# A change to a kernel

A Trainium2 kernel in raw Bass. Each change is traced through the code before it is run; then its result is given, and at the end why.

## The inputs

From the reference program:

~~~python
kernel_name = 'mk_early_fusion_d1_tok_img768_r4_edd465'
~~~

The reference program's inputs, by name, type and shape:

~~~text
x: float32 [32, 112, 112, 3]
txt: float32 [32, 32, 192]
L0_tok_gamma: float32 [3840]
L0_tok_beta: float32 [3840]
L0_tok_W: float32 [3840, 192]
L0_tok_b: float32 [192]
L0_attn_w_qkv: float32 [576, 192]
L0_attn_w_proj: float32 [192, 192]
L0_attn_b_proj: float32 [192]
L0_ffn_ln1_g: float32 [192]
L0_ffn_ln1_b: float32 [192]
L0_ffn_qkv_w: float32 [576, 192]
L0_ffn_proj_w: float32 [192, 192]
L0_ffn_proj_b: float32 [192]
L0_ffn_ln2_g: float32 [192]
L0_ffn_ln2_b: float32 [192]
L0_ffn_gate_w: float32 [8, 192]
L0_ffn_gate_b: float32 [8]
L0_ffn_w1: float32 [8, 768, 192]
L0_ffn_b1: float32 [8, 768]
L0_ffn_w2: float32 [8, 192, 768]
L0_ffn_b2: float32 [8, 192]
~~~

## The kernel

This version passes the check below. Parts that the changes do not touch are left out, as marked.

~~~python
from contextlib import ExitStack
import concourse.bass as bass
from concourse import mybir
ALU = mybir.AluOpType
ACT = mybir.ActivationFunctionType
AX = mybir.AxisListType
F32 = mybir.dt.float32
F16 = mybir.dt.float16
U32 = mybir.dt.uint32
I32 = mybir.dt.int32
IMAGES = 32
SIDE = 7
PATCHES = SIDE * SIDE
TEXT = 32
SEQ = PATCHES + TEXT
DIM = 192
KC = 96
CHUNKS = DIM // KC
HEADS = 12
HEAD = DIM // HEADS
ROWS = 4
GROUPS = HEADS // ROWS
SLOT = 32
PATCH = 16
CHANNELS = 3
CENTER = PATCH * PATCH * CHANNELS
HALO = 4 * PATCH * CHANNELS
FEATURES = CENTER + HALO
SHIFTS = 5
COPIED = SHIFTS * CENTER
CENTER_CHUNKS = CENTER // KC
FEATURE_CHUNKS = FEATURES // KC
PAIR = 2 * PATCHES
PAIRS = IMAGES // 2
BN = 6
EXPERTS = 8
TOP = 2
HIDDEN = 768
HIDDEN_CHUNKS = HIDDEN // 128
TOKENS = IMAGES * SEQ
TILE = 128
REGION = TOKENS + TILE
TILES = (TOP * TOKENS + EXPERTS * (TILE - 1)) // TILE
ROW = DIM + 2
NOWHERE = 1 << 20
LOGIT_AT, RANK_AT, MAX_AT = 200, 216, 224
BLOCKS = 2
ARRIVAL = (0, 3, 1, 4, 2)
BEHIND = PAIRS - 3 * BLOCKS
MOVE_BEHIND = BEHIND + 2
EARLY = IMAGES - 4
ATTN_LOADS = 16 * (3 * BLOCKS + 1)
EPS = 1e-5
CONSTS = 6
ROUTE_LOADS = 8
SLOTS = 4
W1_SIZE = 2 * CHUNKS * HIDDEN
W2_SIZE = 2 * HIDDEN_CHUNKS * DIM
LISTED = TILES + 1
A_SCALE = 16.0
MAX_SCALE = 4096.0
AV = 2 * HEAD + 1
W_SCALE = 256.0
PRODUCTS = ((0, 0), (0, 1), (1, 0))
HALVES = 2
PER_HALF = HIDDEN_CHUNKS // HALVES
COMBINE = 8
def build(nc, t):
    with ExitStack() as ctx:
        def sb(name, shape, dt=F32):
            return ctx.enter_context(nc.sbuf_tensor(name, shape, dt))
        def sem(name):
            return ctx.enter_context(nc.semaphore(name))
        stream = sb("stream", [SEQ, IMAGES, DIM])
# ... lines 75 to 107 left out
        with ExitStack() as embedding:
            def tmp(name, shape):
                return embedding.enter_context(nc.sbuf_tensor(name, shape, F32))
# ... lines 111 to 116 left out
            with nc.sbuf_tensor("w_scaled", [KC, SHIFTS, CENTER_CHUNKS, DIM], F32) as w_scaled:
# ... lines 118 to 127 left out
        with ExitStack() as attention:
            def tmp(name, shape, dt=F32):
                return attention.enter_context(nc.sbuf_tensor(name, shape, dt))
# ... lines 131 to 200 left out
        got = sb("got", [SEQ, 2, TOP, COMBINE, DIM])
        ps_s = ctx.enter_context(nc.psum_tensor("ps_s", [128, ROWS, 512], F32))
        ps_q = ctx.enter_context(nc.psum_tensor("ps_q", [128, 512], F32))
        ps_a = ctx.enter_context(nc.psum_tensor("ps_a", [128, 512], F32))
        ps_o = ctx.enter_context(nc.psum_tensor("ps_o", [128, 512], F32))
        ps_v = ctx.enter_context(nc.psum_tensor("ps_v", [128, 512], F32))
        consts = sem("consts")
        ident_zero = sem("ident_zero")
        mpad_zero = sem("mpad_zero")
        small_in = sem("small_in")
        w_in = sem("w_in")
        shift_in = [sem(f"shift_in{s}") for s in range(SHIFTS)]
        whole_scaled = sem("whole_scaled")
        finishing = sem("finishing")
        pix_in = [sem(f"pix_in{p}") for p in range(2)]
        pixT_in = [sem(f"pixT_in{p}") for p in range(2)]
        pix_used = sem("pix_used")
        attn_in = sem("attn_in")
        text_in = sem("text_in")
        scaled = sem("scaled")
        scaled_pool = sem("scaled_pool")
        folded = sem("folded")
        offset_step = sem("offset_step")
        sums_ps = sem("sums_ps")
        sums_out = sem("sums_out")
        emb_ps = sem("emb_ps")
        emb_raw = sem("emb_raw")
        dve_step = sem("dve_step")
        var_ready = sem("var_ready")
# ... lines 230 to 246 left out
        w_lo_ready = sem("w_lo_ready")
# ... lines 248 to 265 left out
        res_done = sem("res_done")
# ... lines 267 to 310 left out
        y_ps = sem("y_ps")
        y_added = sem("y_added")
        ys_ready = sem("ys_ready")
        ticked = sem("ticked")
        ys_out = [sem(f"ys_out{u}") for u in range(SLOTS)]
        got_in = [sem(f"got_in{p}") for p in range(2)]
        summed = sem("summed")
        summing = sem("summing")
        out_done = sem("out_done")
        block = ctx.enter_context(nc.Block())
        def pipeline(eng, step, lags, split=None):
            first, last = lags + lags % 2, IMAGES - 2
            for n in range(first):
                step(n, n % 2, n)
            begin = first // 2
            if split:
                with eng.Fori(begin, begin + EXPERTS) as pair:
                    step(pair * 2, 0, None)
                    split(pair - begin)
                    step(pair * 2 + 1, 1, None)
                begin += EXPERTS
            with eng.Fori(begin, last // 2) as pair:
                step(pair * 2, 0, None)
                step(pair * 2 + 1, 1, None)
            for n in range(last, IMAGES + lags):
                step(n, n % 2, n)
        def tiles(eng, step, table=None, most=()):
            each = len(most)
            bounded = "the tables hold experts below EXPERTS, and rows of their regions or of the padding"
            def body(quad, known):
                values = ()
                if each:
                    loaded = nc.values_load_multi_w_load_instructions(
                        table[0:1, bass.ds(quad * (SLOTS * each), (SLOTS + 1) * each)], engines=(eng.engine,),
                        min_val=0, max_val=max(most), skip_runtime_bounds_check_because=bounded)[1]
                    values = [x if most[i % each] == max(most) else
                              nc.s_assert_within(x, 0, most[i % each],
                                                 skip_runtime_bounds_check_because=bounded)
                              for i, x in enumerate(loaded)]
                for u in range(SLOTS):
                    step(quad * SLOTS + u, u, quad, None if known is None else known * SLOTS + u,
                         values[u * each:(u + 2) * each])
            body(0, 0)
            with eng.Fori(1, TILES // SLOTS - 1) as quad:
                body(quad, None)
            body(TILES // SLOTS - 1, TILES // SLOTS - 1)
        def runs(known, lag):
            return known is None or 0 <= known - lag < IMAGES
        def lag_of(block):
            return (3, 5)[block]
        by_tile = stream[0:PATCHES].rearrange("s (k i) d -> s k i d", i=2)
        def move(eng, k, second, moved, count=1):
            eng.wait_ge(emb_done, k + count)
            eng.dma_start(by_tile[:, bass.ds(k, count), second, :],
                          raw[second * PATCHES:(second + 1) * PATCHES, bass.ds(k, count), :]).then_inc(moved, 16)
        @block.sync
        def _(sp):
            sp.dma_start(gain[:, :], t["gain"]).then_inc(small_in, 16)
            sp.dma_start(shift[:, :], t["shift"]).then_inc(small_in, 16)
            sp.dma_start(b_row[:, :], t["tok_b"]).then_inc(small_in, 16)
            sp.dma_start(w_halo[:, :, :], t["w_halo"]).then_inc(w_in, 16)
            for s in ARRIVAL:
                sp.dma_start(w_center[:, s], t["w_center"][:, s]).then_inc(shift_in[s], 16)
            def load(k, p, known):
                if known is None or known >= 2:
                    sp.wait_ge(pix_used, k - 1)
                    sp.wait_ge(emb_ps, k - 1)
                sp.dma_start(pix[:, p, :], t["pix"][k]).then_inc(pix_in[p], 16)
                sp.dma_start(pixT[:, p, :, :], t["pixT"][k]).then_inc(pixT_in[p], 16)
# ... lines 380 to 393 left out
            for p in range(2):
                sp.wait_ge(emb_moved[p], 16 * (PAIRS - MOVE_BEHIND))
                sp.wait_ge(moved_late[p], 16 * MOVE_BEHIND // 2)
            sp.wait_ge(w_lo_ready, 3 * BLOCKS)
            def load_expert(e):
                sp.dma_start(w1_whole[:, :, :], t["e1"][e]).then_inc(whole_in, 16)
                sp.dma_start(w2_whole[:, :, :], t["e2"][e]).then_inc(whole_in, 16)
# ... lines 401 to 413 left out
            for p in range(2):
                sp.wait_ge(scattered[p], 16 * TOP * IMAGES // 2)
            sp.wait_ge(tables, 5)
            def fetch(j, u, quad, known, row):
                if known is None or known >= SLOTS:
                    sp.wait_ge(ys_out[u], quad * 16)
                sp.dma_start(picked[:, u, :], t["routed"][bass.ds(row[0], TILE), :]).then_inc(picked_in[u], 16)
            tiles(sp, fetch, row_i, (EXPERTS * REGION,))
            for u in range(SLOTS):
                sp.wait_ge(ys_out[u], 16 * TILES // SLOTS)
            for c in range(IMAGES // COMBINE):
                if c >= 2:
                    sp.wait_ge(summed, c - 1)
                for k in range(TOP):
                    sp.dma_start(got[:, c % 2, k], t["results"][k * TOKENS:(k + 1) * TOKENS, :]
                                 .rearrange("(b s) d -> s b d", s=SEQ)[:, c * COMBINE:(c + 1) * COMBINE, :])\
                        .then_inc(got_in[c % 2], 16)
            for c in range(IMAGES // COMBINE):
                sp.wait_ge(summed, c + 1)
                sp.dma_start(t["out"][c * COMBINE:(c + 1) * COMBINE].rearrange("b s d -> s b d"),
                             stream[:, c * COMBINE:(c + 1) * COMBINE, :]).then_inc(out_done, 16)
            sp.wait_ge(out_done, 16 * (IMAGES // COMBINE))
        @block.gpsimd
        def _(pool):
            nc.gpsimd.memset(ident[:, :], 0.0).then_inc(ident_zero, 1)
            nc.gpsimd.memset(ones[:, :], 1.0).then_inc(consts, 1)
            nc.gpsimd.memset(half[:, :], -0.5).then_inc(consts, 1)
            nc.gpsimd.memset(tick[:, :], 0.0).then_inc(ticked, 1)
            nc.gpsimd.memset(minus_one[:, :], -1.0).then_inc(consts, 1)
            nc.gpsimd.memset(eps[:, :], EPS).then_inc(consts, 1)
            pool.wait_ge(ident_zero, 1)
            nc.gpsimd.affine_select(out=ident[:, :], in_=ident[:, :], compare_op=ALU.not_equal, fill=1.0,
                                    base=0, pattern=[[-1, 128]], channel_multiplier=1).then_inc(consts, 1)
            nc.gpsimd.memset(mpad[:, :, :, :, :], 0.0).then_inc(mpad_zero, 1)
            nc.gpsimd.memset(values[:, :, :, HEAD:HEAD + 1], A_SCALE).then_inc(mpad_zero, 1)
            pool.wait_ge(small_in, 48)
            for s in (3, 4):
                pool.wait_ge(shift_in[s], 16)
                nc.gpsimd.tensor_tensor(w_scaled[:, s], w_center[:, s],
                                        gain[:, s * CENTER_CHUNKS:(s + 1) * CENTER_CHUNKS].unsqueeze(2)
                                        .to_broadcast([KC, CENTER_CHUNKS, DIM]), ALU.mult).then_inc(scaled_pool, 1)
            pool.wait_ge(scaled_pool, 2)
            nc.gpsimd.tensor_tensor(w_scaled[:, 3], w_scaled[:, 3], w_scaled[:, 4], ALU.add).then_inc(scaled_pool, 1)
            pool.wait_ge(w_in, 16)
            n = SHIFTS * CENTER_CHUNKS
            nc.gpsimd.tensor_tensor(w_fold[:, CENTER_CHUNKS:, :], w_halo[:, :, :],
                                    gain[:, n:n + 2].unsqueeze(2).to_broadcast([KC, 2, DIM]), ALU.mult)\
                .then_inc(scaled_pool, 1)
            pool.wait_ge(folded, 1)
            n = SHIFTS * CENTER_CHUNKS
            nc.gpsimd.tensor_tensor(w_halo[:, :, :], w_halo[:, :, :],
                                    shift[:, n:n + 2].unsqueeze(2).to_broadcast([KC, 2, DIM]), ALU.mult)\
                .then_inc(offset_step, 1)
            for s in range(SHIFTS):
                nc.gpsimd.tensor_tensor(w_center[:, s], w_center[:, s],
                                        shift[:, s * CENTER_CHUNKS:(s + 1) * CENTER_CHUNKS].unsqueeze(2)
                                        .to_broadcast([KC, CENTER_CHUNKS, DIM]), ALU.mult).then_inc(offset_step, 1)
            for i, (to, of) in enumerate(((0, 1), (2, 3), (0, 4), (0, 2))):
                pool.wait_ge(offset_step, 1 + SHIFTS + i)
                nc.gpsimd.tensor_tensor(w_center[:, to], w_center[:, to], w_center[:, of], ALU.add)\
                    .then_inc(offset_step, 1)
            beta, total = w_center[:, 0], w_center[:, 1]
            rest = CENTER_CHUNKS // 2
            for i, (beta_by, total_of, total_by) in enumerate((
                    (beta[:, rest:], w_fold[:, 0:rest], w_fold[:, rest:CENTER_CHUNKS]),
                    (beta[:, 2:4], total[:, 0:2], total[:, 2:4]),
                    (w_halo[:, :], total[:, 0:2], w_fold[:, CENTER_CHUNKS:]),
                    (beta[:, 1:2], total[:, 0:1], total[:, 1:2]))):
                pool.wait_ge(offset_step, 5 + SHIFTS + 2 * i)
                n = total_of.shape[1]
                nc.gpsimd.tensor_tensor(beta[:, 0:n], beta[:, 0:n], beta_by, ALU.add).then_inc(offset_step, 1)
                nc.gpsimd.tensor_tensor(total[:, 0:n], total_of, total_by, ALU.add).then_inc(offset_step, 1)
            def root_of_half(half_):
                at = slice(half_ * PAIRS // 2, (half_ + 1) * PAIRS // 2)
                pool.wait_ge(var_ready, half_ + 1)
                nc.gpsimd.tensor_tensor(stat[:, 7, at], stat[:, 6, at], half[0:PAIR, at], ALU.pow).then_inc(rstd_ready, 1)
            root_of_half(0)
            for b in range(BLOCKS):
                for i, (whole, parts) in enumerate(((w_qk, w_qk16), (w_v, w_v16), (w_p, w_p16))):
                    pool.wait_ge(w_hi_ready, 3 * b + i + 1)
                    nc.gpsimd.tensor_tensor(parts[:, b, 1], whole[:, b], parts[:, b, 0], ALU.subtract)\
                        .then_inc(w_lo_ready, 1)
            root_of_half(1)
            nc.gpsimd.memset(seen[:, :, :], 0.0).then_inc(consts, 1)
            tt = nc.gpsimd.tensor_tensor
            def then(instruction, count):
                instruction.then_inc(pool_step, 1)
                pool.wait_ge(pool_step, count)
            def norm(i, p, known):
                if known is None or known >= 2:
                    pool.wait_ge(xn_ready, i - 1)
                pool.wait_ge(stats_ready, i + 1)
                then(tt(veps[:, p], mv_x[:, p, 1:2], eps[0:SEQ, :], ALU.add), 3 * i + 1)
                then(tt(rstd[:, p], veps[:, p], half[0:SEQ, 0:1], ALU.pow), 3 * i + 2)
                then(tt(veps[:, p], mv_x[:, p, 0:1], rstd[:, p], ALU.mult), 3 * i + 3)
                tt(nmr[:, p], veps[:, p], minus_one[0:SEQ, :], ALU.mult).then_inc(norm_ready, 1)
            def low_part(block, i, p):
                pool.wait_ge(p_ready, i + block * IMAGES + 1)
                tt(p_lo[:, p], probs[:, :, :, :], p_hi[:, p], ALU.subtract).then_inc(p_lo_ready, 1)
            def step(n, p, known):
                if runs(known, 1):
                    low_part(0, n - 1, 1 - p)
                if runs(known, -1):
                    norm(n + 1, 1 - p, None if known is None else known + 1)
# ... lines 518 to 520 left out
            for first, last in ((0, EARLY), (EARLY, IMAGES)):
                pool.wait_ge(mv2_ready, last)
                n = slice(first, last)
                mean, var = mv2[:, n, 0], mv2[:, n, 1]
# ... lines 525 to 533 left out
            def root(i, p):
                pool.wait_ge(stats_t, i + IMAGES + 1)
                tt(veps_t[:, p], mv_t[:, p, 1:2], eps[0:SEQ, :], ALU.add).then_inc(root_t, 1)
                pool.wait_ge(root_t, 4 * i + 1)
                tt(rstd_s[:, p], veps_t[:, p], half[0:SEQ, 0:1], ALU.pow).then_inc(root_t, 1)
                pool.wait_ge(root_t, 4 * i + 2)
                tt(mr_s[:, p], mv_t[:, p, 0:1], rstd_s[:, p], ALU.mult).then_inc(root_t, 1)
                pool.wait_ge(root_t, 4 * i + 3)
            def keep(i, p):
                tt(nmr_t[:, i], mr_s[:, p], minus_one[0:SEQ, :], ALU.mult)
                tt(rstd_t[:, i], rstd_s[:, p], ones[0:SEQ, 0:1], ALU.mult).then_inc(kept, 1)
                tt(stream[:, i, :], stream[:, i, :], inner[:, i, :], ALU.add).then_inc(res_done, 1)
            def step(n, p, known):
                if runs(known, 1):
                    low_part(1, n - 1, 1 - p)
                if runs(known, 2):
                    root(n - 2, p)
                if runs(known, 5):
                    pool.wait_ge(slots_ready, n - 4)
                    pool.wait_ge(rows_filled, n - 4)
                if runs(known, 2):
                    tt(nmr_s[:, p], mr_s[:, p], minus_one[0:SEQ, :], ALU.mult).then_inc(root_t, 1)
                    keep(n - 2, p)
                if runs(known, 5):
                    for k in range(TOP):
                        nc.gpsimd.indirect_dma_start(
                            out=t["routed"], out_offset=bass.IndirectOffsetOnAxis(ap=slot[:, 1 - p, k:k + 1], axis=0),
                            in_=rows[:, 1 - p, k, :], in_offset=None).then_inc(scattered[1 - p], 16)
            pipeline(pool, step, 5)
            def send(j, u, quad, known, _):
                pool.wait_ge(ys_ready, j + 1)
                pool.wait_ge(ticked, j + 1)
                tt(tick[:, :], minus_one[0:1, :], eps[0:1, :], ALU.mult).then_inc(ticked, 1)
                nc.gpsimd.indirect_dma_start(
                    out=t["results"],
                    out_offset=bass.IndirectOffsetOnAxis(ap=picked[:, u, DIM + 1:DIM + 2].bitcast(U32), axis=0),
                    in_=ys[:, u, :], in_offset=None, bounds_check=TOP * TOKENS - 1, oob_is_err=False)\
                    .then_inc(ys_out[u], 16)
            tiles(pool, send)
        @block.scalar
        def _(act):
            act.dma_start(stream[PATCHES:SEQ, :, :], t["txt"]).then_inc(text_in, 16)
            act.dma_start(slot_rows[:, :], t["slot_rows"]).then_inc(attn_in, 16)
            act.wait_ge(folded, 1)
            for b in range(BLOCKS):
                act.dma_start(w_qk[:, b], t["qk"][b]).then_inc(attn_in, 16)
                act.dma_start(w_v[:, b], t["v"][b]).then_inc(attn_in, 16)
                act.dma_start(w_p[:, b], t["p"][b]).then_inc(attn_in, 16)
            def stage(k, p):
                act.wait_ge(emb_ps, k + 1)
                nc.scalar.copy(raw[:, k, :], (ps_q, ps_a)[p][0:PAIR, 0:DIM]).then_inc(emb_raw, 1)
# ... lines 585 to 589 left out
            nc.scalar.copy(bias_all[:, :], ps_v[0:PAIR, DIM:2 * DIM]).then_inc(sums_out, 1)
            act.wait_ge(attn_in, ATTN_LOADS)
            weights = [(b, whole, parts) for b in range(BLOCKS)
                       for whole, parts in ((w_qk, w_qk16), (w_v, w_v16), (w_p, w_p16))]
# ... lines 594 to 603 left out
            def normalize(block, i, p):
                if block == 0:
                    act.wait_ge(norm_ready, i + 1)
                    nc.scalar.activation(xn[:, p], stream[:, i, :], ACT.Identity,
                                         bias=nmr[:, p], scale=rstd[:, p]).then_inc(xn_ready, 1)
                    return
                nc.scalar.activation(xn[:, p], stream[:, i, :], ACT.Identity,
                                     bias=nmr2_b[:, i], scale=scale2_b[:, i]).then_inc(xn_ready, 1)
                nc.scalar.activation(inner[:, i, :], stream[:, i, :], ACT.Identity,
                                     bias=nmr_b[:, i], scale=rstd_b[:, i]).then_inc(inner_ready, 1)
            def step(block, n, p, known):
                base = block * IMAGES
                if block and known == lag_of(block):
                    act.wait_ge(norms_ready, 2)
                if runs(known, 0):
                    act.wait_ge(aT_ps, n + base + 1)
                    src = ps_a[0:KC, 0:CHUNKS * SEQ].rearrange("k (c s) -> k c s", c=CHUNKS)
                    if block == 0:
                        nc.scalar.copy(aT[:, p, 0], src).then_inc(aT_hi_ready, 1)
                    else:
                        for c in range(CHUNKS):
                            last = nc.scalar.activation(a32[:, c], src[:, c], ACT.Identity,
                                                        bias=affine[:, 0, 1, c:c + 1], scale=affine[:, 0, 0, c:c + 1])
                        last.then_inc(a32_ready, 1)
                if runs(known, 1):
                    act.wait_ge(st_ps, n + base)
                    scores = ps_s[0:SEQ, :, 0:GROUPS * SEQ].rearrange("k r (g q) -> k r g q", g=GROUPS)
                    nc.scalar.activation(p_hi[:, 1 - p], scores, ACT.Exp, scale=HEAD ** -0.5 / A_SCALE ** 2)
                if runs(known, 2):
                    act.wait_ge(oT_ps, n + base - 1)
                    nc.scalar.copy(oT[0:KC, 0], ps_o[0:KC, 0:CHUNKS * SEQ].rearrange("k (c s) -> k c s", c=CHUNKS))\
                        .then_inc(oT_hi_ready, 1)
                if runs(known, 1):
                    if known is None or known + base >= 2:
                        act.wait_ge(p_lo_ready, n + base - 1)
                    nc.scalar.activation(probs[:, :, :, :], scores, ACT.Exp, scale=HEAD ** -0.5 / A_SCALE ** 2)\
                        .then_inc(p_ready, 1)
                if runs(known, 0):
                    act.wait_ge(qk_ps, n + base + 1)
                    nc.scalar.copy(hi[:, p], ps_q[:, 0:2 * GROUPS * SEQ]
                                   .rearrange("k (a g s) -> k a g s", a=2, g=GROUPS)).then_inc(qk_ready, 1)
                if runs(known, -1):
                    normalize(block, n + 1, 1 - p)
                if block and runs(known, 4):
                    act.wait_ge(gap_ready, n - 3)
                    nc.scalar.activation(egap[:, p], gap[:, p], ACT.Exp).then_inc(egap_ready, 1)
                if block and runs(known, 3):
                    act.wait_ge(tT_ps, n - 2)
                    src = ps_a[0:KC, 0:CHUNKS * SEQ].rearrange("k (c s) -> k c s", c=CHUNKS)
                    for c in range(CHUNKS):
                        last = nc.scalar.activation(tT[0:KC, c], src[:, c], ACT.Identity,
                                                    bias=affine[:, 1, 1, c:c + 1], scale=affine[:, 1, 0, c:c + 1])
                    last.then_inc(tT_ready, 1)
                if block and runs(known, 4):
                    i = n - 4
                    if known is None or known >= 6:
                        act.wait_ge(scattered[p], 16 * (i - p))
                    act.wait_ge(kept, i + 1)
                    for k in range(TOP):
                        last = nc.scalar.activation(rows[:, p, k, 0:DIM], inner[:, i, :], ACT.Identity,
                                                    bias=nmr_t[:, i], scale=rstd_t[:, i])
                    last.then_inc(rows_filled, 1)
                if block and runs(known, 2):
                    i = n - 2
                    act.wait_ge(root_t, 4 * i + 4)
                    nc.scalar.activation(xh[:, p], inner[:, i, :], ACT.Identity,
                                         bias=nmr_s[:, p], scale=rstd_s[:, p]).then_inc(xh_ready, 1)
            def split(e):
                act.wait_ge(whole_in, e * 32 + 32)
                nc.scalar.activation(w1_parts[:, e, 0], w1_whole[:, :, :], ACT.Copy, scale=W_SCALE)
                nc.scalar.activation(w2_parts[:, e, 0], w2_whole[:, :, :], ACT.Copy, scale=W_SCALE).then_inc(hi_ready, 1)
# ... lines 675 to 682 left out
            def activate(j, p, known):
                for half in range(HALVES):
                    if known is None or known >= 2:
                        act.wait_ge(h_ready, j * HALVES + (half + 1 - 2 * HALVES))
                    act.wait_ge(h_ps, j * HALVES + (half + 1))
                    nc.scalar.activation(h32[:, p, half], ps_s[:, 2 * p + half, 0:PER_HALF * TILE]
                                         .rearrange("h (c n) -> h c n", c=PER_HALF),
                                         ACT.Gelu, scale=1 / W_SCALE).then_inc(h32_ready, 1)
                    if known is None or known >= 2:
                        act.wait_ge(y_ps, j - 1)
                    act.wait_ge(h32_ready, j * HALVES + (half + 1))
                    nc.scalar.copy(hs[:, p, 0, half], h32[:, p, half]).then_inc(h_hi_ready, 1)
            def weigh(j, u, quad, known):
                if known is None or known >= SLOTS:
                    act.wait_ge(ys_out[u], quad * 16)
                act.wait_ge(picked_in[u], quad * 16 + 16)
                act.wait_ge(y_added, j + 1)
                nc.scalar.activation(ys[:, u, :], y[:, u % 2], ACT.Copy, scale=picked[:, u, DIM:DIM + 1])\
                    .then_inc(ys_ready, 1)
            def step(j, u, quad, known, _):
                if known is None or known + 1 < TILES:
                    activate(j + 1, (u + 1) % 2, None if known is None else known + 1)
                weigh(j, u, quad, known)
# ... lines 706 to 708 left out
        def _(dve):
            steps = [0]
            def then(instruction):
                instruction.then_inc(dve_step, 1)
                steps[0] += 1
                dve.wait_ge(dve_step, steps[0])
# ... lines 715 to 732 left out
            def statistics(k, p, base, known):
# ... lines 734 to 749 left out
                nc.vector.bn_aggr(mv_k[:, p, 2], bn_e[:, p, :]).then_inc(dve_step, 1)
            def factors(at):
                (m_c, v_c), (m_h, v_h), (m_e, v_e) = ((mv[:, at, j, 0], mv[:, at, j, 1]) for j in range(3))
                d_h, d_e, d, nmean, var = (stat[:, j, at] for j in range(5))
# ... lines 754 to 767 left out
                then(nc.vector.tensor_tensor(var, var, d, ALU.subtract))
                nc.vector.tensor_scalar(stat[:, 6, at], var, 1e-3, None, ALU.add).then_inc(var_ready, 1)
            def finish(first, count):
                for k in [first + i for i in range(count)]:
                    dve.wait_ge(emb_raw, k + 1)
                    nc.vector.scalar_tensor_tensor(out=raw[:, k, :], in0=colsum[:, :], scalar=stat[:, 3:4, k],
                                                   in1=raw[:, k, :], op0=ALU.mult, op1=ALU.add).then_inc(finishing, 1)
                for k in [first + i for i in range(count)]:
                    dve.wait_ge(finishing, k + 1)
                    nc.vector.scalar_tensor_tensor(out=raw[:, k, :], in0=raw[:, k, :], scalar=stat[:, 7:8, k],
                                                   in1=bias_all[:, :], op0=ALU.mult, op1=ALU.add).then_inc(emb_done, 1)
# ... lines 779 to 822 left out
            def place_rows(i, p, known):
                dve.wait_ge(rank_read, i + 1)
                nc.vector.tensor_tensor(placed[:, p], mask[:, p], place[:, p].unsqueeze(1)
                                        .to_broadcast([SEQ, TOP, EXPERTS]), ALU.mult).then_inc(place_step, 1)
                dve.wait_ge(egap_ready, i + 1)
                nc.vector.tensor_scalar(esum[:, p], egap[:, p], 1.0, None, ALU.add).then_inc(place_step, 1)
# ... lines 829 to 832 left out
                dve.wait_ge(place_step, 4 * i + 2)
                nc.vector.reciprocal(rows[:, p, 0, DIM:DIM + 1], esum[:, p]).then_inc(place_step, 1)
                dve.wait_ge(place_step, 4 * i + 4)
                nc.vector.tensor_tensor(rows[:, p, 1, DIM:DIM + 1], rows[:, p, 0, DIM:DIM + 1], egap[:, p], ALU.mult)\
                    .then_inc(slot_step, 1)
                nc.vector.tensor_copy(rows[:, p, :, DIM + 1].bitcast(U32), dest[:, :]).then_inc(slot_step, 1)
                nc.vector.tensor_copy(slot[:, p], slot_f[:, p]).then_inc(slot_step, 1)
                dve.wait_ge(slot_step, 3 * i + 3)
                nc.vector.tensor_scalar(dest[:, :], dest[:, :], float(SEQ), None, ALU.add).then_inc(slots_ready, 1)
            for p in range(2):
                dve.wait_ge(emb_moved[p], 16 * (PAIRS - MOVE_BEHIND))
            dve.wait_ge(text_in, 16)
            dve.wait_ge(mpad_zero, 5)
            dve.wait_ge(consts, CONSTS)
            dve.wait_ge(route_in, 16 * ROUTE_LOADS)
            def step(block, n, p, known):
# ... lines 849 to 878 left out
                if block == 0 and runs(known, -1):
                    nc.vector.bn_stats(bn_x[:, 1 - p, :], stream[:, n + 1, :]).then_inc(bn_done, 1)
                    dve.wait_ge(bn_done, n + 2)
                if block == 0 and runs(known, 3):
# ... lines 883 to 909 left out
                if runs(known, 0):
                    dve.wait_ge(s_ps, n + base + 1)
                    nc.vector.tensor_reduce(mpad[:, p, :, :, HEAD].rearrange("q g r -> q r g"),
                                            ps_s[0:SEQ, :, 0:GROUPS * SEQ].rearrange("q r (g k) -> q r g k", g=GROUPS),
                                            AX.X, ALU.max, negate=True).then_inc(max_ready, 1)
                    dve.wait_ge(parts_ready, n + base + 1)
                    nc.vector.tensor_scalar(k_low[:, p], k_low[:, p], slot_rows[:, 1:2], slot_rows[:, 2:3],
# ... lines 917 to 919 left out
                if runs(known, 2):
                    nc.vector.bn_stats(bn_t[:, p, :], (stream, inner)[block][:, n - 2, :]).then_inc(bn_t_done, 1)
                    dve.wait_ge(bn_t_done, n + base - 1)
                    if block == 0 and (known is None or known >= 4):
# ... lines 924 to 954 left out
            def split(e):
                dve.wait_ge(hi_ready, e + 1)
                for whole, parts in ((w1_whole, w1_parts), (w2_whole, w2_parts)):
                    last = nc.vector.scalar_tensor_tensor(out=parts[:, e, 1], in0=whole[:, :, :], scalar=W_SCALE,
                                                          in1=parts[:, e, 0], op0=ALU.mult, op1=ALU.subtract)
                last.then_inc(lo_ready, 1)
            for b in range(BLOCKS):
                if b == 0:
                    nc.vector.bn_stats(bn_x[:, 0, :], stream[:, 0, :]).then_inc(bn_done, 1)
                    dve.wait_ge(bn_done, 1)
                    nc.vector.bn_aggr(mv_x[:, 0, :], bn_x[:, 0, :]).then_inc(stats_ready, 1)
                pipeline(dve, lambda n, p, known: step(b, n, p, known), lag_of(b), None if b else split)
            count = [0]
            def then(instruction):
                count[0] += 1
                instruction.then_inc(table_step, 1)
                dve.wait_ge(table_step, count[0])
# ... lines 972 to 1002 left out
            for part in range(2):
                last = nc.vector.memset(xs[KC:KC + 1, :, part, :, :], 1.0 - part).then_inc(xs_ones, 1)
            def rows_in(j, p, known):
                dve.wait_ge(x_ps, j + 1)
                for c in range(CHUNKS):
                    last = nc.vector.tensor_scalar(x32[:, p, c], (ps_a, ps_v)[p][0:KC, c * TILE:(c + 1) * TILE],
                                                   affine[:, 1, 0, c:c + 1], affine[:, 1, 1, c:c + 1],
                                                   ALU.mult, ALU.add)
                last.then_inc(x32_ready, 1)
                if known is None or known >= 2:
                    dve.wait_ge(h_ps, j * HALVES + (HALVES - 2 * HALVES))
                dve.wait_ge(x32_ready, j + 1)
                nc.vector.tensor_copy(xs[0:KC, p, 0], x32[:, p]).then_inc(x_hi_ready, 1)
                dve.wait_ge(x_hi_ready, j + 1)
                nc.vector.tensor_tensor(xs[0:KC, p, 1], x32[:, p], xs[0:KC, p, 0], ALU.subtract).then_inc(x_ready, 1)
            def hidden_low(j, p, half):
                dve.wait_ge(h_hi_ready, j * HALVES + (half + 1))
                nc.vector.tensor_tensor(hs[:, p, 1, half], h32[:, p, half], hs[:, p, 0, half], ALU.subtract)\
                    .then_inc(h_ready, 1)
            def add_bias(j, p, known, expert):
                if known is None or known >= 2:
                    dve.wait_ge(ys_ready, j - 1)
                dve.wait_ge(y_ps, j + 1)
                nc.vector.scalar_tensor_tensor(out=y[:, p], in0=(ps_q, ps_o)[p][:, 0:DIM], scalar=1 / W_SCALE,
                                               in1=b2[:, expert, :], op0=ALU.mult, op1=ALU.add).then_inc(y_added, 1)
            def step(j, u, quad, known, expert):
                p = u % 2
                if known is None or known + 1 < TILES:
                    hidden_low(j + 1, 1 - p, 0)
                if known is None or known + 2 < TILES:
                    rows_in(j + 2, p, None if known is None else known + 2)
                if known is None or known + 1 < TILES:
                    hidden_low(j + 1, 1 - p, 1)
                add_bias(j, p, known, expert[0])
            dve.wait_ge(tables, 5)
            dve.wait_ge(b2_in, 16)
            rows_in(0, 0, 0)
            hidden_low(0, 0, 0)
            rows_in(1, 1, 1)
            hidden_low(0, 0, 1)
            tiles(dve, step, expert_i, (EXPERTS - 1,))
            dve.wait_ge(res_done, IMAGES)
            for c in range(IMAGES // COMBINE):
                dve.wait_ge(got_in[c % 2], 32 * (c // 2 + 1))
                to = stream[:, c * COMBINE:(c + 1) * COMBINE, :]
                nc.vector.tensor_tensor(to, to, got[:, c % 2, 0], ALU.add).then_inc(summing, 1)
                dve.wait_ge(summing, c + 1)
                nc.vector.tensor_tensor(to, to, got[:, c % 2, 1], ALU.add).then_inc(summed, 1)
        @block.tensor
        def _(pe):
            pe.wait_ge(small_in, 48)
            pe.wait_ge(consts, 5)
            def embed(k, p, known):
                pe.wait_ge(pixT_in[p], 8 * (k - p) + 16)
                if known is None or known >= 2:
                    pe.wait_ge(emb_raw, k - 1)
                for c in range(FEATURE_CHUNKS):
                    last = pe.matmul((ps_q, ps_a)[p][0:PAIR, 0:DIM], pixT[:, p, c, :], w_fold[:, c, :],
                                     start=(c == 0), stop=(c == FEATURE_CHUNKS - 1))
                last.then_inc(emb_ps, 1)
# ... lines 1063 to 1065 left out
            with pe.Fori(1, BEHIND // 2) as pair:
                embed(pair * 2, 0, None)
                embed(pair * 2 + 1, 1, None)
            pe.wait_ge(offset_step, 5 + SHIFTS + 8)
            pe.matmul(ps_v[0:PAIR, 0:DIM], ones[0:KC, 0:PAIR], w_center[:, 1, 0, :], start=True, stop=True)
            pe.matmul(ps_v[0:PAIR, DIM:2 * DIM], ones[0:KC, 0:PAIR], w_center[:, 0, 0, :], start=True, stop=False)
            pe.matmul(ps_v[0:PAIR, DIM:2 * DIM], ones[0:1, 0:PAIR], b_row[:, :], start=False, stop=True)\
                .then_inc(sums_ps, 1)
            with pe.Fori(BEHIND // 2, PAIRS // 2) as pair:
                embed(pair * 2, 0, None)
                embed(pair * 2 + 1, 1, None)
            pe.wait_ge(attn_in, ATTN_LOADS)
            pe.wait_ge(emb_raw, PAIRS)
            pe.wait_ge(sums_out, 2)
            pe.wait_ge(mpad_zero, 5)
            def heads():
                for g in range(GROUPS):
                    for r in range(ROWS):
                        yield g, r
            parts = [(w, x, c) for c in range(CHUNKS) for w in range(2) for x in range(2 - w)]
            def step(block, n, p, known):
# ... lines 1087 to 1097 left out
                        last = pe.transpose(ps_a[0:KC, c * SEQ:(c + 1) * SEQ], xn[:, p, c * KC:(c + 1) * KC],
                                            ident[0:SEQ, 0:SEQ])
                    last.then_inc(aT_ps, 1)
                if runs(known, 1):
                    pe.wait_ge(qm_ready, n + base)
                    for g, r in heads():
                        rows_ = slice(SLOT * r, SLOT * (r + 1))
                        pe.matmul(ps_s[0:SEQ, r, g * SEQ:(g + 1) * SEQ], hi[rows_, q, 1, g, :],
                                  q_both[rows_, q, g, :], start=True, stop=False)
                        last = pe.matmul(ps_s[0:SEQ, r, g * SEQ:(g + 1) * SEQ], k_low[rows_, q, g, :],
                                         qm[rows_, q, g, :], start=False, stop=True)
                    last.then_inc(st_ps, 1)
                if runs(known, 2):
                    pe.wait_ge(o_ready, n + base - 1)
                    if known is None or known + base >= 3:
                        pe.wait_ge(att_done, n + base - 2)
                    for c in range(CHUNKS):
# ... lines 1115 to 1197 left out
                if block and runs(known, 4):
# ... lines 1199 to 1204 left out
                        pe.wait_ge(seen_ready, i)
                    rank = ps_a[0:SEQ, RANK_AT:RANK_AT + EXPERTS]
                    pe.matmul(rank, before[:, :], hits[:, p], start=True, stop=False)
                    pe.matmul(rank, ones[0:SEQ, 0:SEQ], seen[:, p], start=False, stop=True).then_inc(rank_ps, 1)
            pe.wait_ge(route_in, 16 * ROUTE_LOADS)
            pe.wait_ge(consts, CONSTS)
            for b in range(BLOCKS):
                pe.wait_ge(w_lo_ready, 3 * BLOCKS)
                pipeline(pe, lambda n, p, known: step(b, n, p, known), lag_of(b))
            pe.wait_ge(seen_ready, IMAGES)
            pe.matmul(ps_v[0:1, 0:EXPERTS], ones[0:SEQ, 0:1], seen[:, 0], start=True, stop=True).then_inc(total_ps, 1)
            def rows_in(j, u, quad, known):
                p = u % 2
                if known is None or known >= 2:
                    pe.wait_ge(x32_ready, j - 1)
                pe.wait_ge(picked_in[u], quad * 16 + 16)
                for c in range(CHUNKS):
                    last = pe.transpose((ps_a, ps_v)[p][0:KC, c * TILE:(c + 1) * TILE],
                                        picked[:, u, c * KC:(c + 1) * KC], ident[:, :])
                last.then_inc(x_ps, 1)
# ... lines 1225 to 1251 left out
            def step(j, u, quad, known, first):
                if known is None or known + 1 < TILES:
                    up(j + 1, (u + 1) % 2, None if known is None else known + 1, first[2])
                if known is None or known + 2 < TILES:
                    v = (u + 2) % SLOTS
                    rows_in(j + 2, v, quad + (u + 2) // SLOTS, None if known is None else known + 2)
                down(j, u % 2, known, first[1])
# ... lines 1259 to 1265 left out
def _inputs(inputs):
    import numpy as np
    f = np.float32
    x = np.asarray(inputs["x"])
    side = x.shape[1]
    framed = np.zeros((IMAGES, side + 2, side + 2, CHANNELS), x.dtype)
    framed[:, 1:-1, 1:-1] = x
    r = PATCH
    rows = {}
    tokens = []
    for i in range(SIDE):
        for j in range(SIDE):
            win = framed[:, r * i:r * i + r + 2, r * j:r * j + r + 2]
            tokens.append(np.concatenate([win[:, 1:-1, 1:-1].reshape(IMAGES, -1), win[:, 0, 1:-1].reshape(IMAGES, -1),
                                          win[:, -1, 1:-1].reshape(IMAGES, -1), win[:, 1:-1, 0].reshape(IMAGES, -1),
# ... lines 1281 to 1283 left out
    def by_source(a):
        a = a.reshape(r, r, SHIFTS, CHANNELS, -1)
        n = a.shape[-1]
        own = np.zeros((SHIFTS, r, r, CHANNELS, n), a.dtype)
        own[0] = a[:, :, 0]
        own[1][:, :-1] = a[:, 1:, 1]
        own[2][:, 1:] = a[:, :-1, 2]
        own[3][:-1] = a[1:, :, 3]
        own[4][1:] = a[:-1, :, 4]
        halo = np.concatenate([x.reshape(-1, n) for x in (a[0, :, 3], a[-1, :, 4], a[:, 0, 1], a[:, -1, 2])])
        return (own.reshape(SHIFTS, CENTER_CHUNKS, KC, n).transpose(2, 0, 1, 3), halo.reshape(2, KC, n).transpose(1, 0, 2))
    w_center, w_halo = by_source(np.asarray(inputs["L0_tok_W"]))
    def per_feature(a):
        own, halo = by_source(np.asarray(a).reshape(-1, 1))
        return np.concatenate([own.reshape(KC, -1), halo.reshape(KC, -1)], axis=1)
    def chunked(w):
        return w.reshape(-1, KC, w.shape[-1]).transpose(1, 0, 2)
    def attention(w_qkv, w_proj, b_proj):
        w = np.asarray(w_qkv)
        qk = np.zeros((DIM, 2, GROUPS, ROWS, SLOT), w.dtype)
        for copy in range(SLOT // HEAD):
            qk[..., copy * HEAD:(copy + 1) * HEAD] = w[0:2 * DIM].T.reshape(DIM, 2, GROUPS, ROWS, HEAD)
        p = np.zeros((KC + 1, CHUNKS, DIM), w.dtype)
        p[0:KC] = chunked(np.asarray(w_proj).T)
        p[KC, 0] = np.asarray(b_proj)
        return qk.reshape(CHUNKS, KC, 2, GROUPS, 128).transpose(1, 0, 2, 3, 4), chunked(w[2 * DIM:].T), p
# ... lines 1310 to 1317 left out
    def with_bias(w, b):
        out = np.zeros((*w.shape[:-2], KC + 1, CHUNKS, w.shape[-1]), w.dtype)
        out[..., 0:KC, :, :] = w.reshape(*w.shape[:-2], CHUNKS, KC, w.shape[-1]).swapaxes(-3, -2)
        out[..., KC, 0, :] = b
        return out
# ... lines 1323 to 1341 left out
def kernel(**inputs):
# ... lines 1343 to 1346 left out
    tensors = {name: nc.dram_tensor("in_" + name, a.shape, mybir.dt.from_np(a.dtype), kind="ExternalInput").ap()
               for name, a in arrays.items()}
    tensors["out"] = nc.dram_tensor("out", (IMAGES, SEQ, DIM), F32, kind="ExternalOutput").ap()
    tensors["routed"] = nc.dram_tensor("routed", (EXPERTS * REGION + TILE, ROW), F32, kind="Internal").ap()
    tensors["results"] = nc.dram_tensor("results", (TOP * TOKENS, DIM), F32, kind="Internal").ap()
# ... lines 1352 to 1355 left out
~~~

## The check

Each version is built for the chip and then run in the instruction-level simulator with its race detector on. The run must end, and the outputs must be finite and agree with the reference within bounds. A version can fail by a data race, a semaphore race, a deadlock, NaN or inf, wrong values, a read of memory that it has not written, or a refusal by the build. The simulator fills memory that was never written with NaN and refuses most reads of bytes that still belong to an earlier tile.

## Change 1, to the kernel above

~~~diff
--- before.py
+++ after.py
@@ -61,10 +61,10 @@
 MAX_SCALE = 4096.0
 AV = 2 * HEAD + 1
 W_SCALE = 256.0
-PRODUCTS = ((0, 0), (0, 1), (1, 0))
 HALVES = 2
 PER_HALF = HIDDEN_CHUNKS // HALVES
 COMBINE = 8
+DVE_SHARE = 6
 def build(nc, t):
     with ExitStack() as ctx:
         def sb(name, shape, dt=F32):
@@ -208,7 +208,7 @@
         ident_zero = sem("ident_zero")
         mpad_zero = sem("mpad_zero")
         small_in = sem("small_in")
-        w_in = sem("w_in")
+        halo_in = sem("halo_in")
         shift_in = [sem(f"shift_in{s}") for s in range(SHIFTS)]
         whole_scaled = sem("whole_scaled")
         finishing = sem("finishing")
@@ -217,7 +217,6 @@
         pix_used = sem("pix_used")
         attn_in = sem("attn_in")
         text_in = sem("text_in")
-        scaled = sem("scaled")
         scaled_pool = sem("scaled_pool")
         folded = sem("folded")
         offset_step = sem("offset_step")
@@ -315,7 +314,8 @@
         ys_out = [sem(f"ys_out{u}") for u in range(SLOTS)]
         got_in = [sem(f"got_in{p}") for p in range(2)]
         summed = sem("summed")
-        summing = sem("summing")
+        summing_dve = sem("summing_dve")
+        summing_pool = sem("summing_pool")
         out_done = sem("out_done")
         block = ctx.enter_context(nc.Block())
         def pipeline(eng, step, lags, split=None):
@@ -358,6 +358,14 @@
             return known is None or 0 <= known - lag < IMAGES
         def lag_of(block):
             return (3, 5)[block]
+        def combine(eng, engine, share, summing):
+            eng.wait_ge(res_done, IMAGES)
+            for c in range(IMAGES // COMBINE):
+                eng.wait_ge(got_in[c % 2], 16 * TOP * (c // 2 + 1))
+                to = stream[:, c * COMBINE + share.start:c * COMBINE + share.stop, :]
+                engine.tensor_tensor(to, to, got[:, c % 2, 0, share], ALU.add).then_inc(summing, 1)
+                eng.wait_ge(summing, c + 1)
+                engine.tensor_tensor(to, to, got[:, c % 2, 1, share], ALU.add).then_inc(summed, 1)
         by_tile = stream[0:PATCHES].rearrange("s (k i) d -> s k i d", i=2)
         def move(eng, k, second, moved, count=1):
             eng.wait_ge(emb_done, k + count)
@@ -368,7 +376,7 @@
             sp.dma_start(gain[:, :], t["gain"]).then_inc(small_in, 16)
             sp.dma_start(shift[:, :], t["shift"]).then_inc(small_in, 16)
             sp.dma_start(b_row[:, :], t["tok_b"]).then_inc(small_in, 16)
-            sp.dma_start(w_halo[:, :, :], t["w_halo"]).then_inc(w_in, 16)
+            sp.dma_start(w_halo[:, :, :], t["w_halo"]).then_inc(halo_in, 16)
             for s in ARRIVAL:
                 sp.dma_start(w_center[:, s], t["w_center"][:, s]).then_inc(shift_in[s], 16)
             def load(k, p, known):
@@ -423,13 +431,13 @@
                 sp.wait_ge(ys_out[u], 16 * TILES // SLOTS)
             for c in range(IMAGES // COMBINE):
                 if c >= 2:
-                    sp.wait_ge(summed, c - 1)
+                    sp.wait_ge(summed, 2 * (c - 1))
                 for k in range(TOP):
                     sp.dma_start(got[:, c % 2, k], t["results"][k * TOKENS:(k + 1) * TOKENS, :]
                                  .rearrange("(b s) d -> s b d", s=SEQ)[:, c * COMBINE:(c + 1) * COMBINE, :])\
                         .then_inc(got_in[c % 2], 16)
             for c in range(IMAGES // COMBINE):
-                sp.wait_ge(summed, c + 1)
+                sp.wait_ge(summed, 2 * (c + 1))
                 sp.dma_start(t["out"][c * COMBINE:(c + 1) * COMBINE].rearrange("b s d -> s b d"),
                              stream[:, c * COMBINE:(c + 1) * COMBINE, :]).then_inc(out_done, 16)
             sp.wait_ge(out_done, 16 * (IMAGES // COMBINE))
@@ -454,13 +462,12 @@
                                         .to_broadcast([KC, CENTER_CHUNKS, DIM]), ALU.mult).then_inc(scaled_pool, 1)
             pool.wait_ge(scaled_pool, 2)
             nc.gpsimd.tensor_tensor(w_scaled[:, 3], w_scaled[:, 3], w_scaled[:, 4], ALU.add).then_inc(scaled_pool, 1)
-            pool.wait_ge(w_in, 16)
+            pool.wait_ge(halo_in, 16)
             n = SHIFTS * CENTER_CHUNKS
             nc.gpsimd.tensor_tensor(w_fold[:, CENTER_CHUNKS:, :], w_halo[:, :, :],
                                     gain[:, n:n + 2].unsqueeze(2).to_broadcast([KC, 2, DIM]), ALU.mult)\
                 .then_inc(scaled_pool, 1)
             pool.wait_ge(folded, 1)
-            n = SHIFTS * CENTER_CHUNKS
             nc.gpsimd.tensor_tensor(w_halo[:, :, :], w_halo[:, :, :],
                                     shift[:, n:n + 2].unsqueeze(2).to_broadcast([KC, 2, DIM]), ALU.mult)\
                 .then_inc(offset_step, 1)
@@ -483,17 +490,17 @@
                 n = total_of.shape[1]
                 nc.gpsimd.tensor_tensor(beta[:, 0:n], beta[:, 0:n], beta_by, ALU.add).then_inc(offset_step, 1)
                 nc.gpsimd.tensor_tensor(total[:, 0:n], total_of, total_by, ALU.add).then_inc(offset_step, 1)
-            def root_of_half(half_):
-                at = slice(half_ * PAIRS // 2, (half_ + 1) * PAIRS // 2)
-                pool.wait_ge(var_ready, half_ + 1)
+            def reciprocal_root(part):
+                at = slice(part * PAIRS // 2, (part + 1) * PAIRS // 2)
+                pool.wait_ge(var_ready, part + 1)
                 nc.gpsimd.tensor_tensor(stat[:, 7, at], stat[:, 6, at], half[0:PAIR, at], ALU.pow).then_inc(rstd_ready, 1)
-            root_of_half(0)
+            reciprocal_root(0)
             for b in range(BLOCKS):
                 for i, (whole, parts) in enumerate(((w_qk, w_qk16), (w_v, w_v16), (w_p, w_p16))):
                     pool.wait_ge(w_hi_ready, 3 * b + i + 1)
                     nc.gpsimd.tensor_tensor(parts[:, b, 1], whole[:, b], parts[:, b, 0], ALU.subtract)\
                         .then_inc(w_lo_ready, 1)
-            root_of_half(1)
+            reciprocal_root(1)
             nc.gpsimd.memset(seen[:, :, :], 0.0).then_inc(consts, 1)
             tt = nc.gpsimd.tensor_tensor
             def then(instruction, count):
@@ -570,6 +577,7 @@
                     in_=ys[:, u, :], in_offset=None, bounds_check=TOP * TOKENS - 1, oob_is_err=False)\
                     .then_inc(ys_out[u], 16)
             tiles(pool, send)
+            combine(pool, nc.gpsimd, slice(DVE_SHARE, COMBINE), summing_pool)
         @block.scalar
         def _(act):
             act.dma_start(stream[PATCHES:SEQ, :, :], t["txt"]).then_inc(text_in, 16)
@@ -1041,13 +1049,7 @@
             rows_in(1, 1, 1)
             hidden_low(0, 0, 1)
             tiles(dve, step, expert_i, (EXPERTS - 1,))
-            dve.wait_ge(res_done, IMAGES)
-            for c in range(IMAGES // COMBINE):
-                dve.wait_ge(got_in[c % 2], 32 * (c // 2 + 1))
-                to = stream[:, c * COMBINE:(c + 1) * COMBINE, :]
-                nc.vector.tensor_tensor(to, to, got[:, c % 2, 0], ALU.add).then_inc(summing, 1)
-                dve.wait_ge(summing, c + 1)
-                nc.vector.tensor_tensor(to, to, got[:, c % 2, 1], ALU.add).then_inc(summed, 1)
+            combine(dve, nc.vector, slice(0, DVE_SHARE), summing_dve)
         @block.tensor
         def _(pe):
             pe.wait_ge(small_in, 48)
@@ -1074,7 +1076,6 @@
             with pe.Fori(BEHIND // 2, PAIRS // 2) as pair:
                 embed(pair * 2, 0, None)
                 embed(pair * 2 + 1, 1, None)
-            pe.wait_ge(attn_in, ATTN_LOADS)
             pe.wait_ge(emb_raw, PAIRS)
             pe.wait_ge(sums_out, 2)
             pe.wait_ge(mpad_zero, 5)
@@ -1101,11 +1102,11 @@
                 if runs(known, 1):
                     pe.wait_ge(qm_ready, n + base)
                     for g, r in heads():
-                        rows_ = slice(SLOT * r, SLOT * (r + 1))
-                        pe.matmul(ps_s[0:SEQ, r, g * SEQ:(g + 1) * SEQ], hi[rows_, q, 1, g, :],
-                                  q_both[rows_, q, g, :], start=True, stop=False)
-                        last = pe.matmul(ps_s[0:SEQ, r, g * SEQ:(g + 1) * SEQ], k_low[rows_, q, g, :],
-                                         qm[rows_, q, g, :], start=False, stop=True)
+                        of_head = slice(SLOT * r, SLOT * (r + 1))
+                        pe.matmul(ps_s[0:SEQ, r, g * SEQ:(g + 1) * SEQ], hi[of_head, q, 1, g, :],
+                                  q_both[of_head, q, g, :], start=True, stop=False)
+                        last = pe.matmul(ps_s[0:SEQ, r, g * SEQ:(g + 1) * SEQ], k_low[of_head, q, g, :],
+                                         qm[of_head, q, g, :], start=False, stop=True)
                     last.then_inc(st_ps, 1)
                 if runs(known, 2):
                     pe.wait_ge(o_ready, n + base - 1)
@@ -1208,8 +1209,8 @@
                     pe.matmul(rank, ones[0:SEQ, 0:SEQ], seen[:, p], start=False, stop=True).then_inc(rank_ps, 1)
             pe.wait_ge(route_in, 16 * ROUTE_LOADS)
             pe.wait_ge(consts, CONSTS)
+            pe.wait_ge(w_lo_ready, 3 * BLOCKS)
             for b in range(BLOCKS):
-                pe.wait_ge(w_lo_ready, 3 * BLOCKS)
                 pipeline(pe, lambda n, p, known: step(b, n, p, known), lag_of(b))
             pe.wait_ge(seen_ready, IMAGES)
             pe.matmul(ps_v[0:1, 0:EXPERTS], ones[0:SEQ, 0:1], seen[:, 0], start=True, stop=True).then_inc(total_ps, 1)
@@ -1271,7 +1272,6 @@
     framed = np.zeros((IMAGES, side + 2, side + 2, CHANNELS), x.dtype)
     framed[:, 1:-1, 1:-1] = x
     r = PATCH
-    rows = {}
     tokens = []
     for i in range(SIDE):
         for j in range(SIDE):
~~~

### Trace

1. The diff, hunk by hunk.
- `PRODUCTS` is deleted and `DVE_SHARE = 6` is added.
- Semaphore `w_in` becomes `halo_in` (declaration, SP increment, Pool wait). `scaled` is deleted.
- `summing` splits into `summing_dve` and `summing_pool`. `summed` stays a single semaphore.
- New `combine` helper touches `stream`, `got`, `res_done`, `got_in` and `summed`.
- SP waits on `summed` go from `c - 1` to `2 * (c - 1)` and from `c + 1` to `2 * (c + 1)`.
- Pool: a repeated `n =` is dropped, `root_of_half` is renamed, and `combine` is added after `tiles(pool, send)` on images 6..7 of each chunk.
- DVE: its inline combine becomes `combine` on images 0..5.
- PE: `attn_in` wait removed, `rows_` renamed, `w_lo_ready` wait hoisted out of the block loop.
- `_inputs`: `rows = {}` removed.

2. Deleted names. `PRODUCTS`, `scaled` and `rows` have no use in the printed lines. Parts of `step`, `down`, `_inputs` and the DVE start are left out, so a hidden use cannot be excluded. The verdict does not rest on it. `w_in` has its increment and its only printed wait renamed together, with value 16 on both sides.

3. Dropped `n =`. The earlier `n = SHIFTS * CENTER_CHUNKS` is still in force at `shift[:, n:n + 2]`, because only `pool.wait_ge(folded, 1)` stands between them. Same slice, 40:42.

4. Removed PE wait `attn_in`. What did it protect? PE needs the split weights. Pool's subtraction waits for `w_hi_ready` and increments `w_lo_ready`, once for each of the 6 weights. ACT makes the high parts after `act.wait_ge(attn_in, ATTN_LOADS)`. PE still has `pe.wait_ge(w_lo_ready, 3 * BLOCKS)` before the first block. The chain DMA, ACT, Pool, PE holds for all six weights.

5. Hoisted `w_lo_ready` wait. It was 6 in both block trips and the semaphore only rises. One wait ahead of the loop gives the same order. Renaming `rows_` to `of_head` changes all four operands alike.

6. Operands of `combine`. Chunk c = 0 on DVE: `to = stream[:, 0:6, :]`, shape [81, 6, 192], with `got[:, 0, 0, 0:6]` of shape [81, 6, 192]. On Pool: `stream[:, 6:8, :]` with `got[:, 0, 0, 6:8]`, [81, 2, 192]. Chunk 3: DVE 24:30, Pool 30:32. The union is all 32 images and the parts are disjoint. All are fp32 in SBUF, none in PSUM, from which GpSimd is barred, and Pool's `keep` already adds fp32 operands in SBUF, so they are legal. Both engines start at partition 0 and `got` does not grow.

7. Order before the first add. `stream` was last written by Pool's `keep`, which increments `res_done` 32 times, and both engines wait for 32. Each engine's second add waits on its own semaphore: `summing_dve` or `summing_pool` ≥ c + 1, with a single incrementing engine each. Those pairs are sound.

8. First loads. SP issues c = 0 and c = 1 with no `summed` wait: four DMAs, bringing `got_in[0]` to 32 and `got_in[1]` to 32. DVE waits for 32 on each, and so does Pool. Each total needs every increment issued so far.

9. SP at c = 2: `sp.wait_ge(summed, 2 * (c - 1))`, which is 2. Intended meaning: DVE and Pool have each finished chunk 0. Does the value 2 say that? `summed` takes one increment from each engine per chunk. DVE after chunk 0 gives 1. DVE's next wait is `got_in[1]` ≥ 32, already possible since both first loads were issued unconditionally. No line in `combine` makes DVE wait for Pool between chunk 0 and chunk 1. So DVE can add chunk 1 and bring `summed` to 2 with Pool at zero. The mirror case holds: Pool alone can finish chunks 0 and 1 for value 2 while DVE is in its chunk 0. The wait can be met by {DVE 0, Pool 0}, {DVE 0, DVE 1} or {Pool 0, Pool 1}.

10. Consequence of step 9. SP then issues the load of chunk 2 into `got[:, 0, 0]` and `got[:, 0, 1]`, whole 8-image spans. Pool may still be reading `got[:, 0, 0, 6:8]`. Nothing orders that DMA write after Pool's reads, so an unordered access to `got` follows from the same miscount.

11. Does something earlier keep the engines in step? Pool reaches `combine` after issuing its last `send`, and DVE after its last `add_bias`. SP's loads wait for all `ys_out`, so both may be parked at `got_in[0]` ≥ 32. That aligns the start, not later progress. DVE has 1152 elements per add and Pool 384 per partition. At about one cycle of 0.96 GHz against about 2.6 cycles of 1.2 GHz per element, they take roughly 1.2 µs and 0.8 µs plus overheads. Pacing may well be close at run time, but timing supplies no ordering edge.

12. `got_in[0]` at chunk 2. After SP's early release, `got_in[0]` rises from 32 toward 64 while the lagging engine may not yet have passed its wait for 32. That makes those increments unordered with a wait too. The old code had one incrementing engine, so `summed` ≥ 1 proved its chunk 0 wait had passed.

13. SP at c = 3 waits for 4. Possible sets include DVE 0, 1, 2 plus Pool 0, so Pool's chunk 1 is not proved finished. Same fault.

14. Output stores. At c = 0 the wait is `summed` ≥ 2, yet SP got here after passing 4. Value 4 allows DVE 3 and Pool 1, or Pool 3 and DVE 1; DVE 4 would need chunk 3 loaded, which is issued only after the 4. So chunk 0 is finished by both at that point. At c = 1 the wait is 4, which {DVE 0, 1, 2; Pool 0} meets, and the store would read `stream[:, 14:16]` while Pool still adds. At c = 2 the wait is 6, reachable by DVE 4 plus Pool 2. At c = 3 the wait is 8, the full total, and therefore sound.

15. Deadlock. Total increments are 4 + 4 = 8 and the largest wait is 8. SP's waits 2 and 4 can be met from chunks already loaded: 0 and 1 give up to 4. No cycle appears.

16. Weighing. Weights, shapes, splits and operand legality hold. The fault is the shared counter `summed`, whose intermediate thresholds 2, 4 and 6 can be met by increments of two mutually unordered engines. The first meeting is SP's wait for 2, a semaphore race by construction on any schedule, because the ordering is missing whichever engine is ahead. The data race on `got` and then `stream` is its downstream form. Actual values may come out right under the simulator's timing, but a race detector is on. The forecast is a semaphore race on `summed`, with a data race as the runner-up.

Verdict before the run: it fails with a semaphore race (chance of passing: 5 in 100).

### Result

The version failed with a semaphore race.

~~~text
SemaphoreRace: Pool (I-1026) increments semaphore 225:summed from 2 to 3 and is not ordered after SP (I-418)'s wait for it >= 2, which can be met by DVE (I-4019) (incremented it to 2) and also by this update: on hardware the wait may pass after either.
~~~

## Trying a fix

Step 9 found it: Pool's `I-1026` takes `summed` from 2 to 3, unordered against SP's `I-418` wait for 2, which DVE's `I-4019` can meet. Each engine needs its own counter; SP must wait on both at the loads and the stores, as steps 13 and 14 require.

~~~diff
--- before.py
+++ after.py
@@ -314,5 +314,6 @@
         ys_out = [sem(f"ys_out{u}") for u in range(SLOTS)]
         got_in = [sem(f"got_in{p}") for p in range(2)]
-        summed = sem("summed")
+        summed_dve = sem("summed_dve")
+        summed_pool = sem("summed_pool")
         summing_dve = sem("summing_dve")
         summing_pool = sem("summing_pool")
@@ -359,5 +360,5 @@
         def lag_of(block):
             return (3, 5)[block]
-        def combine(eng, engine, share, summing):
+        def combine(eng, engine, share, summing, summed):
             eng.wait_ge(res_done, IMAGES)
             for c in range(IMAGES // COMBINE):
@@ -432,5 +433,6 @@
             for c in range(IMAGES // COMBINE):
                 if c >= 2:
-                    sp.wait_ge(summed, 2 * (c - 1))
+                    sp.wait_ge(summed_dve, c - 1)
+                    sp.wait_ge(summed_pool, c - 1)
                 for k in range(TOP):
                     sp.dma_start(got[:, c % 2, k], t["results"][k * TOKENS:(k + 1) * TOKENS, :]
@@ -438,5 +440,6 @@
                         .then_inc(got_in[c % 2], 16)
             for c in range(IMAGES // COMBINE):
-                sp.wait_ge(summed, 2 * (c + 1))
+                sp.wait_ge(summed_dve, c + 1)
+                sp.wait_ge(summed_pool, c + 1)
                 sp.dma_start(t["out"][c * COMBINE:(c + 1) * COMBINE].rearrange("b s d -> s b d"),
                              stream[:, c * COMBINE:(c + 1) * COMBINE, :]).then_inc(out_done, 16)
@@ -578,5 +581,5 @@
                     .then_inc(ys_out[u], 16)
             tiles(pool, send)
-            combine(pool, nc.gpsimd, slice(DVE_SHARE, COMBINE), summing_pool)
+            combine(pool, nc.gpsimd, slice(DVE_SHARE, COMBINE), summing_pool, summed_pool)
         @block.scalar
         def _(act):
@@ -1050,5 +1053,5 @@
             hidden_low(0, 0, 1)
             tiles(dve, step, expert_i, (EXPERTS - 1,))
-            combine(dve, nc.vector, slice(0, DVE_SHARE), summing_dve)
+            combine(dve, nc.vector, slice(0, DVE_SHARE), summing_dve, summed_dve)
         @block.tensor
         def _(pe):
~~~

Each counter now has one incrementing engine, so 1 on both proves chunk 0 finished and both `got_in[0]` waits passed before chunk 2 loads. The stores wait for 1 to 4 on each, which both reach. One more semaphore is needed; the last printed number, 225, leaves room below 256. The remaining risk is a fault in left-out lines, such as an access that relied on the removed PE wait on `attn_in`. Chance of passing: 91 in 100.

The patched version passed the check.

The run confirms that separate counters end the reported race and that no other fault stops this check; the patched version was not run on a chip. The patch cures the fault, keeps the split of the adds and gives up no intended overlap. It costs one semaphore. "One more semaphore is needed" is too strong: `summing_dve` and `summing_pool` could also count the second adds. The forecast names left-out lines only as a risk.

## Why change 1 failed

The rule is that of a wait for at least a count: an increment which the wait did not count, but by which it could also be met, must be ordered after the wait or after the increments that it counted. Before the change DVE alone incremented `summed`, so the order of its adds put each later increment behind the counted ones.

A chip can be harmed, by the code: with DVE two chunks ahead, SP reloads `got[:, 0, k]` while Pool may still read `got[:, 0, 0, 6:8]`, and a later store can read `stream` before Pool's adds. No run shows wrong data there.

The trace in hindsight. The forecast before the first run was right, and step 9 decided it. The recount of step 14 holds: value 4 allows three increments from one engine and one from the other, and the c = 1 store is unproved. Two details are false. Step 12 calls the later increments of `got_in[0]` unordered with the lagging engine's wait for 32. Every mix that brings `summed` to 2 holds an add of chunk 0 by an engine that had waited for 32, so the loads of chunk 2, and their increments, come after all the increments that the lagging wait counted, and that is enough. The same holds for `got_in[1]` at the wait for 4. Also, step 3 says that only the wait on `folded` stands between, but the `w_fold` multiply stands there too; it does not change `n`, so the conclusion of step 3 holds. Step 2 depended on left-out lines, as it said; step 4 did too, unsaid, because the lines where ACT makes the high parts are not printed. The patched version keeps those deletions and passes, which settles both for the check. The further faults of steps 10, 13 and 14, on `got` and `stream`, were not reported by the run; by the code the patched version lacks them, because SP waits on both engines' counters.

To carry over. When work counted by one semaphore is split over two engines, list every mix of increments that reaches each intermediate threshold; unless the engines are ordered with each other, doubling such a threshold does not prove that both have finished. A counter that each engine alone increments does; a wait for the full total of all increments may still use one shared counter.
